# A change to a kernel

A Trainium2 kernel in raw Bass. Each change is traced through the code before it is run; then its result is given, and at the end why.

## The inputs

From the reference program:

~~~python
kernel_name = 'mk_conv_preact_d2_conv_nchw8_71512b'
_drawn_inputs = setup_inputs
def setup_inputs(seed: int = 0):
    np.random.seed(seed)
    _w = jnp.asarray
    def _rec_inputs():
        import jax
        import jax.numpy as jnp
        _gk = jax.random.key(seed)
        x = -9.629e-05 + 1 * jax.random.normal(jax.random.fold_in(_gk, 1), (8, 8, 1024, 1024), jnp.float32)
        return x
    x = _rec_inputs()
    def _L0_conv_setup():
        import jax, jax.numpy as jnp
        import numpy as np
        import math
        B, C_IN, C_OUT = (32, 8, 8)
        H, W = (1024, 1024)
        KH, KW = (3, 3)
        STRIDE = 1
        PAD = 1
        key = jax.random.key(seed)
        k1, k2, k3 = jax.random.split(key, 3)
        stdv = math.sqrt(1.0 / (C_IN * KH * KW))
        x = jax.random.normal(k1, (B, C_IN, H, W), dtype=jnp.float32)
        weight = jax.random.uniform(k2, (C_OUT, C_IN, KH, KW), dtype=jnp.float32, minval=-stdv, maxval=stdv)
        bias = jax.random.uniform(k3, (C_OUT,), dtype=jnp.float32, minval=-stdv, maxval=stdv)
        return {'input': x, 'weight': weight, 'bias': bias}
    _L0_conv_all = _L0_conv_setup()
    _L0_conv_in = {k: v for k, v in _L0_conv_all.items() if k in ('weight', 'bias', )}
    del _L0_conv_all
    def _L1_conv_setup():
        import jax, jax.numpy as jnp
        import numpy as np
        key = jax.random.key(seed)
        k1, k2, k3 = jax.random.split(key, 3)
        x = jax.random.normal(k1, (16, 8, 1024, 1024), dtype=jnp.float32)
        weight = jax.random.normal(k2, (8, 8, 3, 3), dtype=jnp.float32) * 0.1
        bias = jax.random.normal(k3, (8,), dtype=jnp.float32) * 0.1
        return {'x': x, 'weight': weight, 'bias': bias}
    _L1_conv_all = _L1_conv_setup()
    _L1_conv_in = {k: v for k, v in _L1_conv_all.items() if k in ('weight', 'bias', )}
    del _L1_conv_all
    return {
        "x": x,
        "L0_conv_weight": _L0_conv_in["weight"],
        "L0_conv_bias": _L0_conv_in["bias"],
        "L1_conv_weight": _L1_conv_in["weight"],
        "L1_conv_bias": _L1_conv_in["bias"],
    }
def setup_inputs(seed=0):
    import zlib
    import numpy as np
    out = dict(_drawn_inputs(seed))
    spreads = {}
    factors = {}
    for name, (base, spread) in spreads.items():
        noise = np.random.default_rng([zlib.crc32(name.encode()), seed]).standard_normal(out[name].shape)
        drawn = base * np.exp(spread * noise) if base else spread * noise
        out[name] = jnp.asarray(drawn.astype(out[name].dtype))
    for name, factor in factors.items():
        out[name] = (out[name] * factor).astype(out[name].dtype)
    return out
~~~

## The kernel

This version passes the check below.

~~~python
from contextlib import ExitStack
import concourse.bass as bass
from concourse import mybir
F32 = mybir.dt.float32
ALU = mybir.AluOpType
ACT = mybir.ActivationFunctionType
AX_X = mybir.AxisListType.X
P = 128
HALF = P // 2
CH = 8
IMAGES = 8
SIDE = 1024
GROUPS = 4
GROUP_CH = CH // GROUPS
GROUP_SIZE = GROUP_CH * SIDE * SIDE
ROWS = P // CH
EPS = 1e-5
BANK = 512
KW = 3
ROWS_IN = 8
ROWS_OUT = 6
BANDS = 2
UNIT_ROWS = BANDS * ROWS_OUT
UNITS = SIDE // UNIT_ROWS
LAST = UNITS
STEPS = UNITS + 1
LAST_ROW = UNITS * UNIT_ROWS
LAST_ROWS = SIDE - LAST_ROW
LAST_MID = LAST_ROWS - 1
LAST_IN = SIDE - ROWS_IN
PAIRS = IMAGES // 2
BOTH = 2 * GROUPS
RING = 4
HEAD = 5
TRIPS = 15
TAIL = HEAD + TRIPS * RING
VALID = 16
OUT_ROWS = BANDS * ROWS_OUT * CH
STAT_ROWS = 256
X_TRIPS = TRIPS + 1
STATS = 2 * CH * SIDE // STAT_ROWS
STAT_SLOTS = 4
STAT_PARTS = STAT_ROWS * SIDE // P // BANK
PER_GROUP = STATS * STAT_PARTS // BOTH
PAIR = 2 * CH
COLS1 = VALID + CH * ROWS_OUT + VALID
INNER, TOP, BOTTOM = range(3)
FIRST, SECOND, LAST_BAND = range(3)
BLOCKS0 = (((8, 0, 1), (16, 1, 2), (32, 5, 2), (48, 3, 2)),
           ((0, 5, 2), (16, 1, 2), (32, 3, 2)),
           ((16, 5, 2), (48, 7, 1)))
PLACES = ((0, 8, 16, 24, 48, 56, 32, 40), (32, 40, 16, 24, 48, 56, 0, 8))
TAKEN_IN = (range(ROWS_IN), range(1, ROWS_IN), range(LAST_ROWS + 1))
MID_PARTS = 80
assert LAST_ROWS == 4 and TAIL <= UNITS - 18
class Window:
    def __init__(self, w, layer, pair, x_pair=None, x_each=0, x_first=0):
        self.w, self.layer, self.pair = w, layer, pair
        self.parity = w % 2
        self.image = 2 * pair
        self.x_pair, self.x_each, self.x_first = x_pair, x_each, x_first
WINDOWS = (Window(0, 0, 0, 1, 4, 0), Window(1, 0, 1, 2, 2, 0), Window(2, 1, 0, 2, 2, STATS // 2),
           Window(3, 0, 2, 3, 2, 0), Window(4, 1, 1, 3, 2, STATS // 2), Window(5, 0, 3),
           Window(6, 1, 2), Window(7, 1, 3))
def same_layer_before(win):
    return sum(v.layer == win.layer for v in WINDOWS[:win.w])
def x_tiles_before(win):
    return STATS + X_TRIPS * sum(v.x_each for v in WINDOWS[:win.w])
def x_uses_before(win, s):
    return STATS // STAT_SLOTS + X_TRIPS * sum(s < v.x_each for v in WINDOWS[:win.w])
def x_slot(win, j):
    if not win.x_each or j % (RING // win.x_each):
        return None
    return j * win.x_each // RING
class Unit:
    def __init__(self, win, b, k=0):
        self.win, self.b, self.k = win, b, k
        self.last = b == LAST
        self.n = k * RING + b
        self.kind = BOTTOM if self.last else TOP if isinstance(self.n, int) and b == 0 else INNER
        self.bank = b % 2
        at = win.w * STEPS + b
        self.slot, self.turn = at % RING, k + at // RING
        self.count = k * RING + at
        self.layer_count = k * RING + (same_layer_before(win) * STEPS + b)
        at = win.w * UNITS + b
        self.out_slot = RING if self.last else at % RING
        self.out_turn = k + at // RING
    def before(self, d):
        at = self.win.w * STEPS + self.b - d
        if at < 0:
            return None
        w, b = divmod(at, STEPS)
        return Unit(WINDOWS[w], b, self.k) if w == self.win.w else Unit(WINDOWS[w], b)
    def after(self, d):
        w, b = divmod(self.win.w * STEPS + self.b + d, STEPS)
        if w == len(WINDOWS):
            return None
        return Unit(WINDOWS[w], b, self.k) if w == self.win.w else Unit(WINDOWS[w], b)
    def out_before(self):
        if self.last:
            return Unit(WINDOWS[self.win.w - 1], LAST) if self.win.w else None
        at = self.win.w * UNITS + self.b - RING
        if at < 0:
            return None
        w, b = divmod(at, UNITS)
        return Unit(WINDOWS[w], b, self.k) if w == self.win.w else Unit(WINDOWS[w], b)
def last_stores(w):
    return sum(2 if v.layer == 0 else LAST_ROWS for v in WINDOWS[:w])
def in_order(engine, win, step):
    for b in range(HEAD):
        step(Unit(win, b), None)
    with engine.Fori(0, TRIPS) as k:
        for j in range(RING):
            step(Unit(win, HEAD + j, k), (j, k))
    for b in range(TAIL, STEPS):
        step(Unit(win, b), None)
def conv_preact_blocks(nc: bass.Bass, x: bass.AP, taps: bass.AP, bias_in: bass.AP,
                       group_sums: bass.AP, out: bass.AP):
    mid = nc.dram_tensor("mid_dram", (IMAGES, SIDE * CH, SIDE), F32).ap()
    x_rows = x.rearrange("n c h w -> (n c h) w")
    with ExitStack() as ctx:
        def sb(name, shape, dt=F32):
            return ctx.enter_context(nc.sbuf_tensor(name, shape, dt))
        def sem(name):
            return ctx.enter_context(nc.semaphore(name))
        x_tile = sb("x_tile", [P, RING, BANDS, SIDE + 2])
        out_tile = sb("out_tile", [P, RING + 1, 2, SIDE])
        stat_tile = sb("stat_tile", [P, STAT_SLOTS, STAT_PARTS * BANK])
        rows0 = sb("rows0", [P, KW + 1, HALF])
        band0 = sb("band0", [P, KW + 1, 3, HALF])
        rows1 = sb("rows1", [P, 3, KW, HALF])
        band1 = sb("band1", [P, 3, KW, COLS1])
        ident1 = sb("ident1", [P, COLS1])
        same_group = sb("same_group", [P, P])
        bias_col = sb("bias_col", [P, 2])
        one = sb("one", [P, HALF])
        own_group = sb("own_group", [P, 2, 2, BOTH])
        mid_group = sb("mid_group", [P, 3, GROUPS])
        average = sb("average", [P, P])
        wts0 = sb("wts0", [P, 2, KW, 3, HALF])
        wts1 = sb("wts1", [P, 2, 2, 3, KW, COLS1])
        bias0 = sb("bias0", [P, 2, 2, 2])
        bias1 = sb("bias1", [P, 2, 3])
        unused = sb("unused", [P, BANK])
        pad = sb("pad", [P, 2, BANDS, 2])
        ones = sb("ones", [P, BANDS, 2])
        bn_x = sb("bn_x", [P, STATS * STAT_PARTS, 6])
        bn_mid = sb("bn_mid", [P, 2, 2, STEPS * 2, 6])
        mv_x = sb("mv_x", [P, BOTH, 2])
        mv_mid = sb("mv_mid", [P, 3, 2, 2])
        share = sb("share", [P, 3, BOTH])
        mean = sb("mean", [P, BOTH])
        shift = sb("shift", [P, 3, BOTH])
        var = sb("var", [P, BOTH])
        root = sb("root", [P, BOTH])
        rstd = sb("rstd", [P, BOTH])
        newton = sb("newton", [P, BOTH])
        picked = sb("picked", [P, 2, 2, BOTH])
        own_mean = sb("own_mean", [P, 2])
        own_rstd = sb("own_rstd", [P, 2])
        taken = sb("taken", [P, 2])
        conv = ctx.enter_context(nc.psum_tensor("conv", [P, 2, 2, SIDE], F32))
        setup_loaded = sem("setup_loaded")
        SETUP = 16 * (3 * ROWS_IN + sum(len(rows) for rows in TAKEN_IN) + 2)
        bands_zeroed = sem("bands_zeroed")
        constants = sem("constants")
        CONSTANTS = 1 + 2 * (1 + ROWS_OUT) + 5 + 4 * 3
        x_loaded = [sem(f"x_loaded{s}") for s in range(RING)]
        stored = [sem(f"stored{s}") for s in range(RING)]
        stored_last = sem("stored_last")
        stat_loaded = [sem(f"stat_loaded{s}") for s in range(STAT_SLOTS)]
        stat_used = sem("stat_used")
        edge_loaded = sem("edge_loaded")
        first_halo, second_halo = sem("first_halo"), sem("second_halo")
        unit_begun, results_seen = sem("unit_begun"), sem("results_seen")
        conv_done = sem("conv_done")
        evicted_a = sem("evicted_a")
        evicted_v = sem("evicted_v")
        mid_taken = sem("mid_taken")
        mean_share, mean_summed, mean_read = sem("mean_share"), sem("mean_summed"), sem("mean_read")
        var_share, var_summed, var_read = sem("var_share"), sem("var_summed"), sem("var_read")
        root_done = sem("root_done")
        pad_known, pads_written = sem("pad_known"), sem("pads_written")
        taken_known, bias_summed = sem("taken_known"), sem("bias_summed")
        wts_ready = sem("wts_ready")
        chain = sem("chain")
        def row_in(unit, band):
            return LAST_IN if unit.last else unit.n * UNIT_ROWS + ROWS_OUT * band
        def halos_through(unit):
            return same_layer_before(unit.win) * UNITS + unit.n
        AGGREGATE, MEAN, VAR, ROOT, WEIGHTS = (TAIL + RING + d for d in (0, 5, 6, 8, 10))
        BIAS = WEIGHTS + 2
        block = ctx.enter_context(nc.Block())
        @block.sync
        def _(sp):
            def load_stat(pair, t, s, used=None):
                if used is not None:
                    sp.wait_ge(stat_used, used)
                sp.dma_start(stat_tile[:, s],
                             x_rows[bass.ds(t * STAT_ROWS + pair * (2 * CH * SIDE), STAT_ROWS), :]
                             .rearrange("(p a) w -> p (a w)", p=P)).then_inc(stat_loaded[s], 16)
            def window(win):
                def step(unit, in_loop):
                    if not in_loop and unit.b == HEAD - 1:
                        for s in range(win.x_each):
                            load_stat(win.x_pair, win.x_first + s, s,
                                      x_tiles_before(win) + s + 1 - win.x_each)
                    if in_loop and x_slot(win, in_loop[0]) is not None:
                        j, k = in_loop
                        s = x_slot(win, j)
                        load_stat(win.x_pair, k * win.x_each + (win.x_first + s + win.x_each), s,
                                  k * win.x_each + (x_tiles_before(win) + s + 1))
                in_order(sp, win, step)
            for s in range(STAT_SLOTS):
                load_stat(0, s, s)
            with sp.Fori(1, STATS // STAT_SLOTS) as k:
                for s in range(STAT_SLOTS):
                    load_stat(0, k * STAT_SLOTS + s, s, k * STAT_SLOTS + (s + 1 - STAT_SLOTS))
            for win in WINDOWS:
                window(win)
            for s in range(RING):
                sp.wait_ge(stored[s], 32 * len(range(s, len(WINDOWS) * UNITS, RING)))
            sp.wait_ge(stored_last, 16 * last_stores(len(WINDOWS)))
        @block.gpsimd
        def _(pool):
            pool.memset(rows0[:, KW, :], 0.0)
            pool.memset(ident1[:, :], 0.0)
            pool.memset(own_group[:, :, :, :], 0.0)
            pool.memset(mid_group[:, :, :], 0.0)
            pool.memset(average[:, :], 1.0 / P)
            pool.memset(one[:, :], 1.0).then_inc(constants, 1)
            made = [1]
            def alone(instruction):
                made[0] += 1
                instruction.then_inc(constants, 1)
                pool.wait_ge(constants, made[0])
            pool.wait_ge(constants, 1)
            for i in range(2):
                half = slice(HALF * i, HALF * (i + 1))
                alone(pool.affine_select(
                    rows0[half, KW].rearrange("p (t c) -> p t c", c=CH),
                    one[half, :].rearrange("p (t c) -> p t c", c=CH),
                    [[-1, ROWS_IN], [-ROWS_IN, CH]], ALU.is_equal, 0.0, 0, 1))
                for row in range(1, ROWS_OUT + 1):
                    alone(pool.affine_select(
                        ident1[half, VALID + row - 1:VALID + CH * ROWS_OUT:ROWS_OUT],
                        one[half, 0:CH], [[-1, CH]], ALU.is_equal, 0.0, -PLACES[i][row], 1))
            alone(pool.affine_select(own_group[:, 0, 0], one[:, 0:BOTH], [[-2 * ROWS_IN, BOTH]],
                                     ALU.is_ge, 0.0, 0, 1))
            alone(pool.affine_select(own_group[:, 0, 0], own_group[:, 0, 0], [[2 * ROWS_IN, BOTH]],
                                     ALU.is_ge, 0.0, 2 * ROWS_IN - 1, -1))
            alone(pool.tensor_copy(own_group[:, 0, 1], own_group[:, 0, 0]))
            pool.wait_ge(setup_loaded, SETUP)
            for i in range(2):
                alone(pool.tensor_scalar(own_group[:, 1, i, GROUPS * i:GROUPS * (i + 1)],
                                         same_group[:, 0:CH:GROUP_CH],
                                         float(ROWS * GROUP_CH), 0.0, ALU.mult, ALU.add))
            for region, steps, start, end, first, below in (
                    (0, UNITS, 0, P, VALID, VALID + OUT_ROWS),
                    (1, 1, 0, HALF // 2, PAIR, 2 * PAIR),
                    (1, 1, HALF // 2, HALF, PAIR, PAIR + CH),
                    (2, 1, 0, HALF // 2, CH, 2 * CH)):
                part = mid_group[start:end, region]
                alone(pool.tensor_scalar(part, same_group[start:end, 0:CH:GROUP_CH],
                                         float(ROWS * GROUP_CH * P * steps * SIDE / GROUP_SIZE),
                                         0.0, ALU.mult, ALU.add))
                alone(pool.affine_select(part, part, [[0, GROUPS]], ALU.is_ge, 0.0, -first, 1))
                alone(pool.affine_select(part, part, [[0, GROUPS]], ALU.is_ge, 0.0, below - 1, -1))
            def wait_for_result(unit):
                pool.wait_ge(evicted_a, unit.count + 1)
                pool.sem_inc(results_seen)
                if unit.win.layer == 1:
                    pool.wait_ge(evicted_v, unit.layer_count + 1)
                    pool.sem_inc(results_seen)
            def store(unit):
                win, slot = unit.win, unit.out_slot
                if unit.last and win.layer == 0:
                    both = mid[win.image:win.image + 2].rearrange("n r w -> r n w")
                    first = CH + UNITS * OUT_ROWS
                    for at, part, rows in ((0, PAIR, PAIR), (PAIR, 3 * PAIR, CH)):
                        pool.dma_start(both[first + at:first + at + rows],
                                       out_tile[part:part + rows, slot, :]).then_inc(stored_last, 16)
                    return
                if win.layer == 0:
                    extra = CH if isinstance(unit.n, int) and unit.n == 0 else 0
                    for i in range(2):
                        pool.dma_start(mid[win.image + i, bass.ds(unit.n * OUT_ROWS + (CH - extra),
                                                                  OUT_ROWS + extra), :],
                                       out_tile[VALID - extra:VALID + OUT_ROWS, slot, i]) \
                            .then_inc(stored[slot], 16)
                    return
                pair = out[win.image:win.image + 2].rearrange("n c r w -> (n c) r w")
                if unit.last:
                    for r in range(LAST_ROWS):
                        pool.dma_start(pair[:, LAST_ROW + r, :],
                                       out_tile[VALID + r:VALID + OUT_ROWS:ROWS_OUT, slot, 0]) \
                          .then_inc(stored_last, 16)
                    return
                for band in range(BANDS):
                    row = unit.n * UNIT_ROWS + band * ROWS_OUT
                    pool.dma_start(pair[:, bass.ds(row, ROWS_OUT), :],
                                   out_tile[VALID:VALID + OUT_ROWS, slot, band]) \
                        .then_inc(stored[slot], 16)
            pads = [0]
            def write_pads(unit):
                pads[0] += 1
                earlier = unit.before(RING)
                if earlier is not None:
                    pool.wait_ge(conv_done, earlier.count + 1)
                pool.tensor_copy(x_tile[:, unit.slot, :, 0:SIDE + 2:SIDE + 1],
                                 pad[:, unit.win.parity]).then_inc(pads_written, 1)
            def copy_first_halo(unit):
                earlier = unit.before(1)
                pool.wait_ge(x_loaded[earlier.slot], (earlier.turn + 1) * 32)
                pool.sem_inc(results_seen)
                pool.wait_ge(pads_written, pads[0])
                pool.tensor_copy(x_tile[0:PAIR, unit.slot, :, 1:SIDE + 1],
                                 x_tile[HALF:HALF + PAIR, earlier.slot, :, 1:SIDE + 1]) \
                    .then_inc(first_halo, 1)
            pool.wait_ge(pad_known, 1)
            for b in range(RING):
                write_pads(Unit(WINDOWS[0], b))
            for win in WINDOWS:
                def step(unit, in_loop):
                    wait_for_result(unit)
                    store(unit)
                    following = unit.after(RING)
                    if following is not None and following.b < RING and not in_loop \
                            and following.win is not win:
                        if following.b == 0:
                            pool.wait_ge(pad_known, following.win.w + 1)
                        if win.layer == 1:
                            halo = unit if unit.last else unit.after(1)
                            pool.wait_ge(first_halo, halos_through(halo))
                        write_pads(following)
                    following = unit.after(2)
                    if following is not None and following.win.layer == 1 and following.b:
                        copy_first_halo(following)
                in_order(pool, win, step)
        @block.scalar
        def _(act):
            act.dma_start(bias_col[:, :], bias_in).then_inc(setup_loaded, 16)
            act.dma_start(same_group[:, :], group_sums[:, 0, :]).then_inc(setup_loaded, 16)
            act.wait_ge(bands_zeroed, 1)
            for r in range(ROWS_IN):
                lo, hi = max(r - 1, 0), min(r + 2, ROWS_IN)
                columns = slice(CH * (lo - r + 1), CH * (hi - r + 1))
                for i in range(2):
                    act.dma_start(rows0[HALF * i + r:HALF * (i + 1):ROWS_IN, 0:KW,
                                        CH * lo:CH * hi],
                                  taps[0, :, :, columns]).then_inc(setup_loaded, 16)
                for i, kind in ((0, INNER), (0, TOP), (0, BOTTOM), (1, INNER)):
                    if r in TAKEN_IN[kind]:
                        place = HALF * i + PLACES[i][r]
                        act.dma_start(rows1[place:place + CH, kind, :, CH * lo:CH * hi],
                                      taps[1, :, :, columns]).then_inc(setup_loaded, 16)
            def evict(unit):
                win, slot, bank = unit.win, unit.out_slot, unit.bank
                act.wait_ge(conv_done, unit.count + 1)
                earlier = unit.out_before()
                if earlier is not None:
                    if unit.last:
                        act.wait_ge(stored_last, 16 * last_stores(win.w))
                    else:
                        act.wait_ge(stored[slot], unit.out_turn * 32)
                    if earlier.win.layer == 0:
                        act.wait_ge(mid_taken, earlier.layer_count + 1)
                if win.layer == 0:
                    parts = HALF if unit.last else P
                    for i in range(2):
                        last = act.activation(out_tile[0:parts, slot, i], conv[0:parts, bank, i],
                                              ACT.Identity,
                                              bias=bias0[0:parts, win.parity, int(unit.last),
                                                         i:i + 1])
                else:
                    last = act.activation(out_tile[:, slot, 0], conv[:, bank, 0], ACT.Identity,
                                          bias=bias1[:, win.parity, unit.kind:unit.kind + 1])
                last.then_inc(evicted_a, 1)
            def load(unit):
                win, slot = unit.win, unit.slot
                if win.layer == 0 and not unit.last:
                    for band in range(BANDS):
                        rows = x[win.image:win.image + 2, :, bass.ds(row_in(unit, band), ROWS_IN), :]
                        act.dma_start(x_tile[:, slot, band, 1:SIDE + 1],
                                      rows.rearrange("n c r w -> (n c) r w")) \
                            .then_inc(x_loaded[slot], 16)
                    return
                if win.layer == 0:
                    for i in range(2):
                        act.dma_start(x_tile[HALF * i:HALF * (i + 1), slot, 0, 1:SIDE + 1],
                                      x[win.image + i, :, LAST_IN:SIDE, :]) \
                            .then_inc(x_loaded[slot], 16)
                    return
                def load_rows(part, first, rows, done):
                    both = mid[win.image:win.image + 2, bass.ds(first, rows), :]
                    act.dma_start(x_tile[part:part + rows, slot, :, 1:SIDE + 1],
                                  both.rearrange("n r w -> r n w")).then_inc(done, 16)
                first = unit.n * OUT_ROWS + CH
                if unit.last:
                    load_rows(PAIR, first, PAIR, x_loaded[slot])
                    load_rows(3 * PAIR, first + PAIR, CH, x_loaded[slot])
                    return
                if unit.kind == TOP:
                    load_rows(CH, 0, CH, edge_loaded)
                load_rows(VALID, first, MID_PARTS, x_loaded[slot])
                load_rows(P - PAIR, first + MID_PARTS, PAIR, x_loaded[slot])
            def copy_second_halo(unit):
                act.wait_ge(x_loaded[unit.slot], (unit.turn + 1) * 32)
                act.activation(x_tile[HALF + HALF // 2:HALF + HALF // 2 + PAIR, unit.slot, :,
                                      1:SIDE + 1],
                               x_tile[HALF // 2:HALF // 2 + PAIR, unit.slot, :, 1:SIDE + 1],
                               ACT.Identity).then_inc(second_halo, 1)
            def wait_for_mid(win):
                done = next(v.w for v in WINDOWS if v.layer == 0 and v.pair == win.pair) + 1
                for s in range(RING):
                    act.wait_ge(stored[s], 32 * len(range(s, done * UNITS, RING)))
                act.wait_ge(stored_last, 16 * last_stores(done))
            def take_root(n):
                act.wait_ge(var_read, n + 1)
                act.activation(root[:, :], var[:, :], ACT.Sqrt).then_inc(root_done, 1)
            for b in range(RING):
                load(Unit(WINDOWS[0], b))
            take_root(0)
            for win in WINDOWS:
                act.wait_ge(wts_ready, win.w + 1)
                def step(unit, in_loop):
                    if not in_loop and unit.b == ROOT and win.w + 1 < len(WINDOWS):
                        take_root(win.w + 1)
                    evict(unit)
                    following = unit.after(RING)
                    if following is not None:
                        if following.b == 0 and following.win.layer == 1:
                            wait_for_mid(following.win)
                        neighbour = unit.after(1)
                        if win.layer == 1 and neighbour is not None and neighbour.win is win:
                            act.wait_ge(first_halo, halos_through(neighbour))
                        load(following)
                    following = unit.after(2)
                    if following is not None and following.win.layer == 1 and not following.last:
                        copy_second_halo(following)
                in_order(act, win, step)
        @block.tensor
        def _(pe):
            def mean_sum(n, bank):
                pe.wait_ge(mean_share, n + 1)
                regions = 1 if WINDOWS[n].layer == 0 else 3
                for region in range(regions):
                    last = nc.tensor.matmul(conv[:, bank, 1, BANK:BANK + BOTH], average[:, :],
                                            share[:, region], start=(region == 0),
                                            stop=(region == regions - 1))
                last.then_inc(mean_summed, 1)
            def var_sum(n, bank):
                pe.wait_ge(var_share, n + 1)
                regions = 1 if WINDOWS[n].layer == 0 else 3
                for region in range(regions):
                    last = nc.tensor.matmul(conv[:, bank, 1, BANK:BANK + BOTH], average[:, :],
                                            share[:, region], start=(region == 0),
                                            stop=(region == regions - 1))
                last.then_inc(var_summed, 1)
            def own(i):
                return slice(VALID * i, VALID * i + HALF)
            def bias_sum(n, bank):
                pe.wait_ge(taken_known, n + 1)
                if WINDOWS[n].layer == 0:
                    for kind, band, layout in ((0, 0, FIRST), (0, 1, SECOND), (1, 0, LAST_BAND)):
                        for i in range(2):
                            half = slice(HALF * i, HALF * (i + 1))
                            to = conv[HALF * band:HALF * (band + 1), bank, i,
                                      BANK + kind:BANK + kind + 1]
                            for kw in range(KW):
                                last = nc.tensor.matmul(to, band0[half, kw, layout],
                                                        taken[half, 0:1], start=(kw == 0),
                                                        stop=(kw == KW - 1))
                else:
                    for kind in range(3):
                        for i in range(2):
                            to = conv[HALF * i:HALF * (i + 1), bank, 0,
                                      BANK + kind:BANK + kind + 1]
                            for kw in range(KW):
                                nc.tensor.matmul(to, band1[0:HALF, kind, kw, own(i)],
                                                 taken[0:HALF, i:i + 1], start=(kw == 0), stop=False)
                            last = nc.tensor.matmul(to, ident1[0:HALF, own(i)],
                                                    bias_col[0:HALF, 1:2], start=False, stop=True)
                last.then_inc(bias_summed, 1)
            def wait_for_bank(earlier):
                pe.wait_ge(evicted_a, earlier.count + 1)
                if earlier.win.layer == 1:
                    pe.wait_ge(evicted_v, earlier.layer_count + 1)
            def convolve(unit, read=None):
                win, slot, bank = unit.win, unit.slot, unit.bank
                pe.wait_ge(x_loaded[slot], (unit.turn + 1) * 32)
                if win.layer == 1:
                    if unit.kind == TOP:
                        pe.wait_ge(edge_loaded, 16 * (same_layer_before(win) + 1))
                    else:
                        pe.wait_ge(first_halo, halos_through(unit))
                    if not unit.last:
                        pe.wait_ge(second_halo, halos_through(unit) + 1)
                if isinstance(unit.n, int) and unit.n < RING:
                    pe.wait_ge(pads_written, win.w * RING + unit.n + 1)
                pe.sem_inc(unit_begun)
                for c in range(0, SIDE, BANK):
                    if c and read is not None:
                        pe.wait_ge(*read)
                    for kw in range(KW):
                        for half in range(1 if unit.last and win.layer else 2):
                            for middle in range(1 if unit.last and not win.layer else 2):
                                if win.layer == 0:
                                    i, band = half, middle
                                    weights = wts0[HALF * i:HALF * (i + 1), win.parity, kw,
                                                   LAST_BAND if unit.last else band]
                                    to = conv[HALF * band:HALF * (band + 1), bank, i, c:c + BANK]
                                else:
                                    band, i = half, middle
                                    weights = wts1[HALF * band:HALF * (band + 1), win.parity, i,
                                                   INNER if band else unit.kind, kw, own(i)]
                                    to = conv[HALF * i:HALF * (i + 1), bank, band, c:c + BANK]
                                last = nc.tensor.matmul(
                                    to, weights,
                                    x_tile[HALF * half:HALF * (half + 1), slot, middle,
                                           c + kw:c + kw + BANK],
                                    start=(kw == 0), stop=(kw == KW - 1))
                last.then_inc(conv_done, 1)
            pe.wait_ge(setup_loaded, SETUP)
            pe.wait_ge(constants, CONSTANTS)
            mean_sum(0, 0)
            var_sum(0, 1)
            bias_sum(0, 0)
            for win in WINDOWS:
                pe.wait_ge(wts_ready, win.w + 1)
                def step(unit, in_loop):
                    earlier = unit.before(2)
                    if earlier is not None:
                        wait_for_bank(earlier)
                    read = None
                    if not in_loop and win.w + 1 < len(WINDOWS):
                        if unit.b == MEAN:
                            mean_sum(win.w + 1, unit.bank)
                            read = mean_read, win.w + 2
                        if unit.b == VAR:
                            var_sum(win.w + 1, unit.bank)
                            read = var_read, win.w + 2
                        if unit.b == BIAS:
                            bias_sum(win.w + 1, unit.bank)
                            read = wts_ready, win.w + 2
                    convolve(unit, read)
                in_order(pe, win, step)
        @block.vector
        def _(dve):
            steps = [0]
            def after_all(instruction):
                steps[0] += 1
                return instruction.then_inc(chain, 1)
            def wait_for_all():
                dve.wait_ge(chain, steps[0])
            def take_x(t, s):
                for q in range(STAT_PARTS):
                    last = dve.bn_stats(
                        bn_x[:, bass.ds(t * STAT_PARTS + q, 1), :].rearrange("p a b -> p (a b)"),
                        stat_tile[:, s, q * BANK:(q + 1) * BANK])
                last.then_inc(stat_used, 1)
            def take_mid(unit):
                parts = HALF if unit.last else P
                dve.wait_ge(evicted_a, unit.count + 1)
                for i in range(2):
                    for h in range(SIDE // BANK):
                        last = dve.bn_stats(
                            bn_mid[0:parts, unit.win.pair % 2, i, bass.ds(unit.n * 2 + h, 1), :]
                            .rearrange("p a b -> p (a b)"),
                            out_tile[0:parts, unit.out_slot, i, h * BANK:(h + 1) * BANK])
                last.then_inc(mid_taken, 1)
            def evict(unit):
                if unit.last:
                    dve.engine_nop().then_inc(evicted_v, 1)
                    return
                win, slot, bank = unit.win, unit.out_slot, unit.bank
                dve.wait_ge(conv_done, unit.count + 1)
                earlier = unit.out_before()
                if earlier is not None:
                    dve.wait_ge(stored[slot], unit.out_turn * 32)
                    if earlier.win.layer == 0:
                        dve.wait_ge(mid_taken, earlier.layer_count + 1)
                dve.tensor_scalar(out_tile[:, slot, 1], conv[:, bank, 1],
                                  bias1[:, win.parity, INNER:INNER + 1], None, ALU.add) \
                    .then_inc(evicted_v, 1)
            def aggregate_x(g):
                return dve.bn_aggr(mv_x[:, g, :],
                                   bn_x[:, g * PER_GROUP:(g + 1) * PER_GROUP, :]
                                   .rearrange("p a b -> p (a b)"))
            def aggregate_mid(of, region, i):
                first, end = ((0, 2 * UNITS), (2 * UNITS, 2 * STEPS), (0, 2))[region]
                return dve.bn_aggr(mv_mid[:, region, i, :],
                                   bn_mid[:, of.pair % 2, i, first:end, :]
                                   .rearrange("p a b -> p (a b)"))
            def mean_shares(n):
                of = WINDOWS[n]
                wait_for_all()
                if of.layer == 0:
                    dve.tensor_copy(share[:, 0], mv_x[:, :, 0]).then_inc(mean_share, 1)
                    return
                for region in range(3):
                    for i in range(2):
                        last = dve.tensor_scalar(share[:, region, i * GROUPS:(i + 1) * GROUPS],
                                                 mid_group[:, region],
                                                 mv_mid[:, region, i, 0:1], None, ALU.mult)
                last.then_inc(mean_share, 1)
            def var_shares(n, bank):
                of = WINDOWS[n]
                dve.wait_ge(mean_summed, n + 1)
                after_all(dve.tensor_copy(mean[:, :], conv[:, bank, 1, BANK:BANK + BOTH]))
                wait_for_all()
                dve.engine_nop().then_inc(mean_read, 1)
                if of.layer == 0:
                    after_all(dve.tensor_tensor(shift[:, 0], mv_x[:, :, 0], mean[:, :],
                                                ALU.subtract))
                    wait_for_all()
                    after_all(dve.tensor_tensor(shift[:, 0], shift[:, 0], shift[:, 0], ALU.mult))
                    wait_for_all()
                    dve.tensor_tensor(share[:, 0], shift[:, 0], mv_x[:, :, 1], ALU.add) \
                       .then_inc(var_share, 1)
                    return
                for region in range(3):
                    for i in range(2):
                        own = slice(i * GROUPS, (i + 1) * GROUPS)
                        last = dve.tensor_scalar(shift[:, region, own], mean[:, own],
                                                 mv_mid[:, region, i, 0:1], None, ALU.subtract)
                after_all(last)
                wait_for_all()
                after_all(dve.tensor_tensor(shift[:, :, :], shift[:, :, :], shift[:, :, :],
                                            ALU.mult))
                wait_for_all()
                for region in range(3):
                    for i in range(2):
                        own = slice(i * GROUPS, (i + 1) * GROUPS)
                        last = dve.scalar_tensor_tensor(share[:, region, own], shift[:, region, own],
                                                        mv_mid[:, region, i, 1:2],
                                                        mid_group[:, region], ALU.add, ALU.mult)
                last.then_inc(var_share, 1)
            def variance(n, bank):
                dve.wait_ge(var_summed, n + 1)
                dve.tensor_scalar(var[:, :], conv[:, bank, 1, BANK:BANK + BOTH], EPS, None,
                                  ALU.add).then_inc(var_read, 1)
            def make_weights(n):
                win = WINDOWS[n]
                layer, parity = win.layer, win.parity
                dve.wait_ge(root_done, n + 1)
                after_all(dve.reciprocal(rstd[:, :], root[:, :]))
                wait_for_all()
                after_all(dve.tensor_tensor(newton[:, :], rstd[:, :], rstd[:, :], ALU.mult))
                wait_for_all()
                after_all(dve.tensor_tensor(newton[:, :], newton[:, :], var[:, :], ALU.mult))
                wait_for_all()
                after_all(dve.tensor_scalar(newton[:, :], newton[:, :], -0.5, 1.5, ALU.mult,
                                            ALU.add))
                wait_for_all()
                after_all(dve.tensor_tensor(rstd[:, :], rstd[:, :], newton[:, :], ALU.mult))
                wait_for_all()
                for i in range(2):
                    dve.tensor_tensor(picked[:, 0, i], own_group[:, layer, i], mean[:, :], ALU.mult)
                    dve.tensor_tensor(picked[:, 1, i], own_group[:, layer, i], rstd[:, :], ALU.mult)
                after_all(dve.engine_nop())
                wait_for_all()
                dve.tensor_reduce(own_mean[:, :], picked[:, 0], AX_X, ALU.add)
                after_all(dve.tensor_reduce(own_rstd[:, :], picked[:, 1], AX_X, ALU.add))
                wait_for_all()
                after_all(dve.tensor_scalar(taken[:, :], own_mean[:, :], -1.0, None, ALU.mult))
                wait_for_all()
                dve.tensor_tensor(taken[:, :], taken[:, :], own_rstd[:, :], ALU.mult) \
                   .then_inc(taken_known, 1)
                for i in range(2):
                    last = dve.tensor_scalar(pad[:, parity, i], ones[:, i], own_mean[:, i:i + 1],
                                             None, ALU.mult)
                last.then_inc(pad_known, 1)
                if layer == 0:
                    after_all(dve.tensor_scalar(wts0[:, parity], band0[:, 0:KW],
                                                own_rstd[:, 0:1], None, ALU.mult))
                    wait_for_all()
                    dve.tensor_tensor(wts0[:, parity, 1], wts0[:, parity, 1], band0[:, KW], ALU.add)
                else:
                    for i in range(2):
                        last = dve.tensor_scalar(wts1[:, parity, i], band1[:, :, :, :],
                                                 own_rstd[:, i:i + 1], None, ALU.mult)
                    after_all(last)
                    wait_for_all()
                    for i in range(2):
                        for kind in range(3):
                            dve.tensor_tensor(wts1[:, parity, i, kind, 1],
                                              wts1[:, parity, i, kind, 1], ident1[:, :], ALU.add)
            def make_bias(n, bank):
                win = WINDOWS[n]
                dve.wait_ge(bias_summed, n + 1)
                if win.layer == 0:
                    for kind, parts in ((0, P), (1, HALF)):
                        for i in range(2):
                            last = dve.tensor_scalar(bias0[0:parts, win.parity, kind, i:i + 1],
                                                     conv[0:parts, bank, i,
                                                          BANK + kind:BANK + kind + 1],
                                                     bias_col[0:parts, 0:1], None, ALU.add)
                else:
                    last = dve.tensor_copy(bias1[:, win.parity], conv[:, bank, 0, BANK:BANK + 3])
                last.then_inc(wts_ready, 1)
            dve.memset(rows0[:, 0:KW, :], 0.0)
            after_all(dve.memset(rows1[:, :, :, :], 0.0))
            wait_for_all()
            dve.engine_nop().then_inc(bands_zeroed, 1)
            dve.memset(band0[:, :, :, :], 0.0)
            dve.memset(band1[:, :, :, :], 0.0)
            dve.memset(ones[:, :, :], 1.0)
            after_all(dve.memset(unused[:, :], 0.0))
            wait_for_all()
            for parity in range(2):
                for i in range(2):
                    for h in range(2):
                        last = dve.bn_stats(bn_mid[HALF:P, parity, i, 2 * LAST + h, :],
                                            unused[HALF:P, :])
            after_all(last)
            with dve.Fori(0, STATS // STAT_SLOTS) as k:
                for s in range(STAT_SLOTS):
                    dve.wait_ge(stat_loaded[s], (k + 1) * 16)
                    take_x(k * STAT_SLOTS + s, s)
            dve.wait_ge(stat_used, STATS)
            for g in range(BOTH):
                last = aggregate_x(g)
            after_all(last)
            wait_for_all()
            dve.wait_ge(setup_loaded, SETUP)
            dve.wait_ge(constants, CONSTANTS)
            for layout in range(3):
                for column, row, rows in BLOCKS0[layout]:
                    dve.tensor_copy(band0[:, :, layout, column:column + CH * rows],
                                    rows0[:, :, CH * row:CH * (row + rows)])
            for kind in range(3):
                last = dve.tensor_copy(
                    band1[:, kind, :, VALID:VALID + CH * ROWS_OUT]
                    .rearrange("p k (c t) -> p k c t", t=ROWS_OUT),
                    rows1[:, kind, :, CH:CH * (ROWS_OUT + 1)].rearrange("p k (t c) -> p k c t", c=CH))
            after_all(last)
            mean_shares(0)
            var_shares(0, 0)
            variance(0, 1)
            make_weights(0)
            make_bias(0, 0)
            for win in WINDOWS:
                n = win.w + 1
                following = WINDOWS[n] if n < len(WINDOWS) else None
                def prepare(b):
                    if following is None:
                        return
                    at = b - AGGREGATE
                    if 0 <= at < 4:
                        if at == 0:
                            if following.layer == 0:
                                dve.wait_ge(stat_used, x_tiles_before(following))
                            else:
                                dve.wait_ge(mid_taken, (following.pair + 1) * STEPS)
                        if following.layer == 0:
                            for g in range(2 * at, 2 * at + 2):
                                last = aggregate_x(g)
                        elif at < 2:
                            last = aggregate_mid(following, 0, at)
                        else:
                            aggregate_mid(following, at - 1, 0)
                            last = aggregate_mid(following, at - 1, 1)
                        after_all(last)
                        if at == 3:
                            mean_shares(n)
                    if b == MEAN:
                        var_shares(n, b % 2)
                    if b == VAR:
                        variance(n, b % 2)
                    if b == WEIGHTS:
                        make_weights(n)
                    if b == BIAS:
                        make_bias(n, b % 2)
                def step(unit, in_loop):
                    if not in_loop:
                        prepare(unit.b)
                    j, k = in_loop or (unit.b - TAIL, TRIPS)
                    if 0 <= j < RING and x_slot(win, j) is not None:
                        s = x_slot(win, j)
                        dve.wait_ge(stat_loaded[s], (k + (x_uses_before(win, s) + 1)) * 16)
                        take_x(k * win.x_each + (win.x_first + s), s)
                    if win.layer:
                        evict(unit)
                    else:
                        take_mid(unit)
                in_order(dve, win, step)
def _taps(weight, np):
    return np.transpose(np.asarray(weight)[:, :, ::-1, :], (1, 3, 2, 0)).reshape(CH, KW, -1)
def _group_sums(np):
    channel, row = np.arange(P) % CH, np.arange(P) // CH
    same = (channel[:, None] // GROUP_CH) == (channel[None, :] // GROUP_CH)
    inner = (row >= 1) & (row <= ROWS - 2)
    parts = (same / (ROWS * GROUP_CH), same * inner[:, None] / GROUP_SIZE,
             same * (row == 0)[:, None] / GROUP_SIZE,
             same * (row == ROWS - 1)[:, None] / GROUP_SIZE)
    return np.ascontiguousarray(np.stack(parts, axis=1), dtype=np.float32)
def kernel(x, L0_conv_weight, L0_conv_bias, L1_conv_weight, L1_conv_bias):
    import numpy as np
    import concourse.bacc as bacc
    from concourse.bass_utils import run_bass_kernel_spmd
    biases = np.stack([np.asarray(L0_conv_bias), np.asarray(L1_conv_bias)], axis=1)
    arrays = {
        "x_dram": np.ascontiguousarray(x),
        "taps_dram": np.ascontiguousarray(np.stack([_taps(L0_conv_weight, np),
                                                    _taps(L1_conv_weight, np)])),
        "bias_dram": np.ascontiguousarray(np.tile(biases, (ROWS, 1))),
        "group_sums_dram": _group_sums(np),
    }
    nc = bacc.Bacc("TRN2", target_bir_lowering=False, num_devices=1)
    args = [nc.dram_tensor(name, a.shape, mybir.dt.from_np(a.dtype), kind="ExternalInput").ap()
            for name, a in arrays.items()]
    out = nc.dram_tensor("out_dram", (IMAGES, CH, SIDE, SIDE), F32, kind="ExternalOutput").ap()
    conv_preact_blocks(nc, *args, out)
    result = run_bass_kernel_spmd(nc, [arrays], core_ids=[0])
    return result.results[0]["out_dram"]
~~~

## The check

Each version is built for the chip and then run in the instruction-level simulator with its race detector on. The run must end, and the outputs must be finite and agree with the reference within bounds. A version can fail by a data race, a semaphore race, a deadlock, NaN or inf, wrong values, a read of memory that it has not written, or a refusal by the build. The simulator fills memory that was never written with NaN and refuses most reads of bytes that still belong to an earlier tile.

## Change 1, to the kernel above

~~~diff
--- before.py
+++ after.py
@@ -302,7 +302,7 @@
                     pool.dma_start(pair[:, bass.ds(row, ROWS_OUT), :],
                                    out_tile[VALID:VALID + OUT_ROWS, slot, band]) \
                         .then_inc(stored[slot], 16)
-            pads = [0]
+            pads, copied = [0], [0, 0]
             def write_pads(unit):
                 pads[0] += 1
                 earlier = unit.before(RING)
@@ -318,6 +318,18 @@
                 pool.tensor_copy(x_tile[0:PAIR, unit.slot, :, 1:SIDE + 1],
                                  x_tile[HALF:HALF + PAIR, earlier.slot, :, 1:SIDE + 1]) \
                     .then_inc(first_halo, 1)
+                if isinstance(unit.n, int):
+                    copied[0] = halos_through(unit)
+            def copy_second_halo(unit):
+                pool.wait_ge(x_loaded[unit.slot], (unit.turn + 1) * 32)
+                pool.sem_inc(results_seen)
+                pool.wait_ge(pads_written, pads[0])
+                pool.tensor_copy(x_tile[HALF + HALF // 2:HALF + HALF // 2 + PAIR, unit.slot, :,
+                                        1:SIDE + 1],
+                                 x_tile[HALF // 2:HALF // 2 + PAIR, unit.slot, :, 1:SIDE + 1]) \
+                    .then_inc(second_halo, 1)
+                if isinstance(unit.n, int):
+                    copied[1] = halos_through(unit) + 1
             pool.wait_ge(pad_known, 1)
             for b in range(RING):
                 write_pads(Unit(WINDOWS[0], b))
@@ -330,13 +342,14 @@
                             and following.win is not win:
                         if following.b == 0:
                             pool.wait_ge(pad_known, following.win.w + 1)
-                        if win.layer == 1:
-                            halo = unit if unit.last else unit.after(1)
-                            pool.wait_ge(first_halo, halos_through(halo))
+                        pool.wait_ge(first_halo, copied[0])
+                        pool.wait_ge(second_halo, copied[1])
                         write_pads(following)
                     following = unit.after(2)
                     if following is not None and following.win.layer == 1 and following.b:
                         copy_first_halo(following)
+                    if following is not None and following.win.layer == 1 and not following.last:
+                        copy_second_halo(following)
                 in_order(pool, win, step)
         @block.scalar
         def _(act):
@@ -405,12 +418,6 @@
                     load_rows(CH, 0, CH, edge_loaded)
                 load_rows(VALID, first, MID_PARTS, x_loaded[slot])
                 load_rows(P - PAIR, first + MID_PARTS, PAIR, x_loaded[slot])
-            def copy_second_halo(unit):
-                act.wait_ge(x_loaded[unit.slot], (unit.turn + 1) * 32)
-                act.activation(x_tile[HALF + HALF // 2:HALF + HALF // 2 + PAIR, unit.slot, :,
-                                      1:SIDE + 1],
-                               x_tile[HALF // 2:HALF // 2 + PAIR, unit.slot, :, 1:SIDE + 1],
-                               ACT.Identity).then_inc(second_halo, 1)
             def wait_for_mid(win):
                 done = next(v.w for v in WINDOWS if v.layer == 0 and v.pair == win.pair) + 1
                 for s in range(RING):
@@ -436,9 +443,6 @@
                         if win.layer == 1 and neighbour is not None and neighbour.win is win:
                             act.wait_ge(first_halo, halos_through(neighbour))
                         load(following)
-                    following = unit.after(2)
-                    if following is not None and following.win.layer == 1 and not following.last:
-                        copy_second_halo(following)
                 in_order(act, win, step)
         @block.tensor
         def _(pe):
~~~

### Trace

1. The diff, hunk by hunk.
 - Pool: `pads = [0]` becomes `pads, copied = [0], [0, 0]`, two trace-time counters.
 - Pool: `copy_first_halo` records `copied[0]`. A new `copy_second_halo` waits on x_loaded and pads_written, copies partitions 32..47 to 96..111 of one x_tile slot, increments `second_halo` and records `copied[1]`.
 - Pool step: before `write_pads`, two unconditional waits replace the layer-1 wait on `first_halo`. After `copy_first_halo` comes the second copy.
 - Act: the definition and call of `copy_second_halo` go, with their wait on `x_loaded`.

2. Constants. UNITS = 1024 // 12 = 85, STEPS = 86, LAST = 85. The head is b 0..4, the loop 5..64, the tail 65..85. Layers run 0,0,1,0,1,0,1,1. In layer 1 the loads write partitions 16..95 and 112..127, plus 8..15 at TOP. The halo copies fill 0..15 and 96..111.

3. Is the new operand legal on Pool? The copy is SBUF to SBUF, 16 partitions, starting at 32 and 96, fp32 on both sides. No PSUM is involved. `copy_first_halo` already moves 64..79 to 0..15 with the same free shape. The offset is static even in the loop, since `slot` comes from `at % RING`. Legal.

4. Does each copy see loaded data? Take window 2, b=0: at = 172, slot 0, turn 43. The wait is `x_loaded[0] >= 44*32 = 1408`, two DMAs of 16 per unit. Act issues that load in window 1 at b=82, after `wait_for_mid`. The TOP edge load uses `edge_loaded` and touches 8..15 only. In the loop the wait is `(k + at//RING + 1)*32`, as PE uses. The source bytes 32..47 come from `load_rows(VALID, first, MID_PARTS, ...)`, so they have landed.

5. Does the write to 96..111 collide with an older reader? The slot's previous conv, unit u-4, reads those partitions. `load(u)` is issued by Act after `act.wait_ge(conv_done, unit.count + 1)` for u-4, and Pool waits for that load to complete. If u-4 was layer 0, its own load was consumed by the same conv. The chain holds.

6. Can a later load overwrite 32..47 while Pool still reads them? Act used to run the copy itself; it no longer does. Load of u+4 into u's slot follows conv_done for u. PE reaches that through `pe.wait_ge(second_halo, halos_through(unit) + 1)`, for every non-last layer-1 unit. The increment is attached to the Pool copy, so it fires at completion. The WAR is closed by that PE line. The same chain keeps the next x_loaded increment behind Pool's wait, so that wait has one possible set of increments. A last unit gets no second copy.

7. What else rode on Act's removed x_loaded wait? Act issues DMAs into x_tile and evicts PSUM. A reload of a slot is behind conv_done, and PE waits x_loaded itself. The source of the first halo is protected by `act.wait_ge(first_halo, halos_through(neighbour))`, which stays. out_tile reuse rests on `stored`, `stored_last` and `mid_taken`, all kept. `take_root` waits `var_read`. Nothing depended on the removed wait.

8. Pool neighbours. The Trainium skill's GPSIMD page warns that consecutive Pool instructions are no barrier between Q7 cores. Is there a dependence between the copies? First halo of u+2 writes 0..15 of slot u+2 and reads 64..79 of slot u+1. Second halo of u+2 reads 32..47 and writes 96..111 of slot u+2. The next first halo reads 64..79 of slot u+2. These ranges are disjoint. Pad columns 0 and 1025 are outside `1:SIDE+1`, and the copy also waits `pads_written >= pads[0]`.

9. Are the `copied` values reachable and right? First copies run b=1..85, 85 per window; after b the count is 85*L+b, equal to `halos_through`. Second copies run b=0..84; after b the count is 85*L+b+1, as recorded. `write_pads` runs at b 82..85, in the tail, where n is an integer. Window 2, b=82: step 81 copied b=83, so waits are first 83, second 84; both were issued by Pool before. At b=85: first 85 and second 85. Window 6, b=85: step 84 copied window 7 b=0, so second = 256 and first = 255, both already issued. Pool waits only for its own earlier instructions.

10. Layer-0 windows. In window 0 both waits are for 0 and hold at once. Window 1, b=85: step 84 copied window 2 b=0, so `copied[1]` = 1, issued. For window 3 the values stay 85 and 85. In the loop the symbolic n leaves `copied` untouched, and the tail refreshes it before any `write_pads`. The dropped layer-1 condition loses nothing: the old target at b=82 was 83, the same.

11. Could the move deadlock? Pool step u waits evicted_a(u), and in layer 1 evicted_v(u), then x_loaded for u+1 and u+2. Load u+2 is issued at Act step u-2, behind conv_done(u-2), first_halo(u-1), issued at Pool step u-3, and an out_tile store of an earlier step. PE at u needs second_halo(u), issued at Pool step u-2. PE at u+2 needs the copy from Pool step u, and conv u does not depend on it. All edges point backwards. At the boundary, window 1 b=84 waits the load of window 2 b=0, issued at Act step 82. `wait_for_mid` needs only window 0 stores, all issued long before. No cycle closes.

12. `write_pads` against second copies in the same slot: at step u the slot is that of u, whose conv is done, hence its second copy too. Outstanding copies are in other slots, and are waited for anyway. The next pad value reaches no unfinished unit.

13. Semaphore order: `second_halo` has a single source, Pool, with copies separated by evicted_a waits per step, the same structure as `first_halo`. PE's count for window 2 b=0 is 0+0+1 = 1, met by its first copy. `results_seen` is never waited on.

14. Weighing. No fault was found. The riskiest new access is Pool's read of 32..47 against Act's later reload, closed by PE's `second_halo` wait ahead of `conv_done`. Values are an fp32 copy on either engine. The forecast is that the version passes.

Verdict before the run: it passes the check (chance of passing: 90 in 100).

### Result

The version passed the check.

## Why change 1 passed

A near version failed with a data race:

~~~text
RaceCondition: Serialization hazard (Pool instruction with Q7 core 0 reading SBUF partitions 32-47 then Pool instruction with Q7 core 2 reading SBUF partitions 32-47): the earlier instruction is Pool instruction #396 and engine Pool is only synchronized with Pool instructions through #395 when the current instruction issues; two Q7 cores both reading, or both writing, the same 16 SBUF partitions at the same time can corrupt data and hang the Pool engine (seen on trn2 hardware). Make the Pool engine wait for the earlier instruction's completion before it issues the current one.
Earlier instruction:
[cut]
~~~

From that version to this one:

~~~diff
--- before.py
+++ after.py
@@ -303,5 +303,5 @@
                                    out_tile[VALID:VALID + OUT_ROWS, slot, band]) \
                         .then_inc(stored[slot], 16)
-            pads = [0]
+            pads, copied = [0], [0, 0]
             def write_pads(unit):
                 pads[0] += 1
@@ -319,4 +319,6 @@
                                  x_tile[HALF:HALF + PAIR, earlier.slot, :, 1:SIDE + 1]) \
                     .then_inc(first_halo, 1)
+                if isinstance(unit.n, int):
+                    copied[0] = halos_through(unit)
             def copy_second_halo(unit):
                 pool.wait_ge(x_loaded[unit.slot], (unit.turn + 1) * 32)
@@ -327,4 +329,6 @@
                                  x_tile[HALF // 2:HALF // 2 + PAIR, unit.slot, :, 1:SIDE + 1]) \
                     .then_inc(second_halo, 1)
+                if isinstance(unit.n, int):
+                    copied[1] = halos_through(unit) + 1
             pool.wait_ge(pad_known, 1)
             for b in range(RING):
@@ -339,9 +343,6 @@
                         if following.b == 0:
                             pool.wait_ge(pad_known, following.win.w + 1)
-                        if win.layer == 1:
-                            halo = unit if unit.last else unit.after(1)
-                            pool.wait_ge(first_halo, halos_through(halo))
-                            pool.wait_ge(second_halo, min(halos_through(halo) + 1,
-                                                          halos_through(halo) - halo.n + UNITS))
+                        pool.wait_ge(first_halo, copied[0])
+                        pool.wait_ge(second_halo, copied[1])
                         write_pads(following)
                     following = unit.after(2)
~~~

The most fragile place is a second-halo copy followed by `write_pads` on Pool. The copy starts at partition 32, so its core 0 reads 32-47. `write_pads` starts at partition 0, so its core 2 reads 32-47 of `pad`. The message gives the rule: two Q7 cores must not read the same 16 partitions at once, so Pool must wait for the earlier instruction's completion.

The message names the cores and partitions but no source lines, so the pair is likely window 1. Step 84 copies window 2, b=0. Step 85 then writes pads for window 2, b=3. The near version waited only under `if win.layer == 1:`, and window 1 is layer 0. Waiting for window 1's own result does not cover the copy. Windows 3 and 5 have the same shape.

Window 6 had the condition but too low a target: at b=85 the `min(...)` gives 255, while the copy for window 7, b=0, is number 256.

Now `copied[1]` is set to `halos_through(unit) + 1` at each tail copy, and `pool.wait_ge(second_halo, copied[1])` precedes every `write_pads` at a window change: 1 in window 1, 256 in window 6. The opposite order is closed by `pool.wait_ge(pads_written, pads[0])` in the copy. Each operand of both halo copies is 16 partitions, all on core 0, so they share no partitions across cores.

The trace in hindsight. Steps 9 and 10 decided it: they checked the recorded counts, including 1 in window 1 and 256 in window 6. Step 8 raised the lack of a barrier between Q7 cores but tested only data overlap between bytes; it did not consider two cores reading 32-47, which is what the near version failed on. Step 12 notes that outstanding copies "are waited for anyway", without that reason.

False: step 10, "For window 3 the values stay 85 and 85": at b=85 `copied[1]` is 86, since step 84 copied window 4, b=0. False: step 2, "the loads write partitions 16..95 and 112..127": the last unit loads 16..31 and 48..55.

The pass settles, in the simulator, the deadlock doubt of step 11. Chip behaviour: not run.

To carry over. To carry over: when a copy between partitions moves to Pool, count each operand's Q7 cores from its start partition and check that a completion wait or an explicit drain separates it from every Pool instruction that, through another core, reads the same 16 partitions it reads or writes the same 16 it writes, window changes included.
